# A change to a kernel

A Trainium2 kernel in Tile for eight cores. Each change is traced through the code before it is run; then its result is given, and at the end why.

## The inputs

From the reference program:

~~~python
kernel_name = 'mk_seq_preln_d1_jaxref_r8_ccb9d7'
~~~

The reference program's inputs, by name, type and shape, before any split over the cores:

~~~text
L0_attn_x: bfloat16 [4, 256, 256]
L0_attn_wq: bfloat16 [2048, 256]
L0_attn_wk: bfloat16 [512, 256]
L0_attn_wv: bfloat16 [512, 256]
L0_attn_wo: bfloat16 [256, 2048]
L0_ffn_W1: bfloat16 [1024, 256]
L0_ffn_W2: bfloat16 [256, 1024]
L0_ffn_W3: bfloat16 [1024, 256]
~~~

## The kernel

This version passes the check below.

~~~python
import itertools
import numpy as np
import ml_dtypes
import concourse.bass as bass
from concourse import mybir
BF = mybir.dt.bfloat16
F32 = mybir.dt.float32
AF = mybir.ActivationFunctionType
ALU = mybir.AluOpType
def input_shard_spec():
    g = ("core_b", "hbm")
    every = ("core_a", "core_b", "hbm")
    return {
        "L0_attn_x": ("core_a", None, None),
        "L0_attn_wq": (g, None),
        "L0_attn_wk": (g, None),
        "L0_attn_wv": (g, None),
        "L0_attn_wo": (None, g),
        "L0_ffn_W1": (every, None),
        "L0_ffn_W2": (every, None),
        "L0_ffn_W3": (every, None),
    }
def _hadamard(n):
    h = np.ones((1, 1), np.float32)
    while h.shape[0] < n:
        h = np.block([[h, h], [h, -h]])
    return h
def _constants():
    bf = ml_dtypes.bfloat16
    c = {}
    pos = np.arange(256, dtype=np.float64)
    inv = 1.0 / 10000.0 ** (np.arange(0, 128, 2, dtype=np.float64) / 128)
    ang = np.concatenate([inv, inv])[:, None] * pos[None, :]
    c["trig"] = np.concatenate([np.cos(ang), np.sin(ang)], axis=1)
    h8 = _hadamard(8)
    mix = np.zeros((32, 4, 2, 8, 32), np.float32)
    for g in range(2):
        for al in range(4):
            for a in range(8):
                mix[:, al, g, a, :] = h8[a, 2 * al + g] * np.eye(32) / 32.0
    fold = np.zeros((128, 144), np.float32)
    for r in range(8):
        for p in range(16):
            fold[16 * r + p, 32 * (r // 4) + p + 16] = 1.0
    c["late"] = np.concatenate([mix.reshape(128, 512), _hadamard(128), fold], axis=1)
    diff = pos[None, :] - pos[:128, None]
    masks = np.zeros((8, 128, 1026), np.float64)
    for core in range(8):
        for h in range(4):
            lam = 2.0 ** (-8.0 * (4 * (core % 4) + h + 1) / 16)
            masks[core, :, 256 * h:256 * h + 256] = np.where(diff >= 0, np.exp(-lam * np.maximum(diff, 0)), 0.0)
        if core % 4 == 0:
            masks[core, :, 1024:1026] = 1.0
    c["mask"] = masks
    return {k: np.ascontiguousarray(v).astype(bf) for k, v in c.items()}
def kernel(tc, ins, outs):
    nc = tc.nc
    consts = {k: nc.inline_tensor(v, name="kc_" + k) for k, v in _constants().items()}
    pid = nc.sync.partition_id()
    groups = [list(range(8))]
    x_in = ins["L0_attn_x"]
    out_rows = outs[0].rearrange("b s d -> (b s) d")
    with (
        tc.sbuf_pool(name="sb", bufs=1) as sb,
        tc.psum_pool(name="ps", bufs=1) as ps,
    ):
        def S(shape, dt, name):
            return sb.tile(shape, dt, name=name)
        ring = itertools.cycle(range(6))
        def P(shape, dt, name, bank=None):
            bank = next(ring) if bank is None else bank
            return ps.tile(shape, dt, name=name, tag=f"bank{bank}", bufs=1)
        x_sb = [S([128, 2, 256], BF, f"x_sb{b}") for b in range(2)]
        xs = [S([128, 2, 256], BF, f"xs{b}") for b in range(2)]
        part = [S([128, 2, 256], BF, f"part{b}") for b in range(2)]
        parts = [S([128, 2, 256], BF, f"parts{b}") for b in range(2)]
        fino = [S([64, 256], BF, f"fino{b}") for b in range(2)]
        fin = [S([128, 4, 256], BF, f"fin{b}") for b in range(2)]
        ident_t = S([128, 128], BF, "ident")
        ident = ident_t[:]
        trig_t = S([128, 2, 256], BF, "trig")
        trig = trig_t[:]
        late = S([128, 784], BF, "late")
        mix = late[:, 0:512].rearrange("p (g c) -> p g c", g=2)
        had = late[:, 512:640]
        fold = late[:, 640:784]
        core_t = S([128, 1026], BF, "core_t")
        mask = core_t[:, 0:1024].rearrange("p (h c) -> p h c", h=4)
        share = core_t[:, 1024:1025].rearrange("p (a c) -> p a c", a=1)
        wq = S([128, 4, 256], BF, "wq")
        wk = S([128, 256], BF, "wk")
        wv = S([128, 256], BF, "wv")
        wo = S([128, 2, 512], BF, "wo")
        w1 = S([128, 256], BF, "w1")
        w3 = S([128, 256], BF, "w3")
        w2 = S([128, 2, 128], BF, "w2")
        agi = S([128, 512], BF, "agi")
        ag = S([128, 8, 512], BF, "ag")
        ag2 = S([128, 8, 256], BF, "ag2")
        hid = [S([128, 8, 128], BF, f"hid{b}") for b in range(2)]
        xc2 = [S([128, 256], BF, f"xc2{b}") for b in range(2)]
        dg = [S([128, 64], BF, f"dg{b}") for b in range(2)]
        agi2 = S([128, 256], BF, "agi2")
        half = S([128, 4], F32, "half")
        warm = S([128, 512], BF, "warm")
        wqT = S([128, 2, 4, 128], BF, "wqT")
        wkT = S([128, 2, 128], BF, "wkT")
        wvT = S([128, 2, 128], BF, "wvT")
        woT = S([128, 4, 256], BF, "woT")
        xnT = S([128, 2, 512], BF, "xnT")
        ET = mybir.EngineType
        with (
            tc.collective(
                replica_groups=groups, shared_outs=[t[:] for t in (ag, ag2, *parts, *fin)], sems=11
            ) as cc,
            tc.manual_schedule(engines={ET.PE, ET.Activation, ET.DVE, ET.Pool, ET.SP}),
        ):
            sems = iter(cc.sems)
            def send(dst, src, **kw):
                sem = next(sems)
                inc = cc.remote_dma_broadcast_einops(dst, src, remote_sem=sem, **kw)
                cc.wait_inc(sem, inc, acquire=[dst])
            nc.scalar.preload_act_table_set("sqrt_and_others")
            nc.vector.memset(warm[:], 0.0)
            nc.vector.memset(half[:], -0.5)
            nc.sync.dma_start(out=x_sb[0][:], in_=x_in[0].rearrange("(h p) d -> p h d", p=128))
            nc.sync.dma_start(out=wk[:], in_=ins["L0_attn_wk"][:, :])
            wq_in = ins["L0_attn_wq"].rearrange("(h e) d -> e h d", e=128)
            for hp in range(2):
                nc.sync.dma_start(out=wq[:, 2 * hp:2 * hp + 2], in_=wq_in[:, 2 * hp:2 * hp + 2])
            nc.sync.dma_start(out=x_sb[1][:], in_=x_in[1].rearrange("(h p) d -> p h d", p=128))
            nc.sync.dma_start(out=wv[:], in_=ins["L0_attn_wv"][:, :])
            nc.sync.dma_start(out=trig_t[:], in_=consts["trig"].rearrange("p (c i) -> p c i", c=2))
            nc.sync.dma_start(
                out=core_t[:], in_=consts["mask"][bass.ds(pid, 1)].rearrange("o p c -> (o p) c")
            )
            nc.gpsimd.memset(ident, 1.0)
            nc.gpsimd.affine_select(
                out=ident, in_=ident, pattern=[[-1, 128]], compare_op=ALU.is_equal, fill=0.0, base=0,
                channel_multiplier=1,
            )
            nc.gpsimd.dma_start(out=w1[:], in_=ins["L0_ffn_W1"][:, :])
            nc.gpsimd.dma_start(out=w3[:], in_=ins["L0_ffn_W3"][:, :])
            nc.gpsimd.dma_start(
                out=w2[:], in_=ins["L0_ffn_W2"].rearrange("d (a g p) -> (d a) g p", g=2, p=128)
            )
            nc.gpsimd.dma_start(out=late[:], in_=consts["late"][:, :])
            for b in range(2):
                nc.gpsimd.memset(xc2[b][64:128], 0.0)
                nc.gpsimd.memset(dg[b][64:128], 0.0)
                nc.gpsimd.memset(hid[b][:, :, 64:128], 0.0)
            nc.sync.dma_start(out=wo[:], in_=ins["L0_attn_wo"].rearrange("(k p) e -> p k e", p=128))
            spin_t = P([128, 512], F32, "spin", bank=6)
            def spin(n, cols=512):
                for _ in range(n):
                    nc.tensor.matmul(spin_t[:, 0:cols], warm[:, 0:128], warm[:, 0:cols], start=True, stop=True)
            mv_t = S([128, 4, 2], F32, "mv")
            ve_t, rs_t, rsq_t = [S([128, 4], F32, n) for n in ("ve", "rs", "rsq")]
            ln = []
            for b in range(2):
                two = slice(2 * b, 2 * b + 2)
                ln.append(dict(
                    st=S([128, 2, 6], F32, f"st{b}"), mv=mv_t[:, two], rs=rs_t[:, two], rs2=rsq_t[:, two],
                    xn=S([128, 2, 256], BF, f"xn{b}"), nm=S([128, 1], F32, f"nm{b}"),
                ))
            def ln1_stats(b, hs=(0, 1)):
                t = ln[b]
                for h in hs:
                    nc.vector.bn_stats(out=t["st"][:, h, :], in_=x_sb[b][:, h, :])
            def ln1_aggr(b, h):
                t = ln[b]
                nc.vector.bn_aggr(out=t["mv"][:, h, :], in_=t["st"][:, h, :])
            def ln1_mean(b):
                junk = S([128, 256], BF, f"junk{b}")
                nc.scalar.activation(
                    junk[:], x_sb[b][:, 1, :], AF.Identity, scale=-1.0 / 256, accum_out=ln[b]["nm"][:]
                )
            def ln1_scales():
                nc.gpsimd.tensor_scalar(out=ve_t[:], in0=mv_t[:, :, 1], scalar1=1e-5, scalar2=None, op0=ALU.add)
                nc.gpsimd.tensor_tensor(out=rs_t[:], in0=ve_t[:], in1=half[:], op=ALU.pow)
                nc.gpsimd.tensor_tensor(out=rsq_t[:], in0=rs_t[:], in1=rs_t[:], op=ALU.mult)
            def ln1_center(b):
                t = ln[b]
                nc.vector.tensor_scalar(
                    out=t["xn"][:, 0, :], in0=x_sb[b][:, 0, :], scalar1=t["mv"][:, 0, 0:1], scalar2=None,
                    op0=ALU.subtract,
                )
                mean, op = (t["nm"][:], ALU.add) if b == 0 else (t["mv"][:, 1, 0:1], ALU.subtract)
                nc.vector.tensor_scalar(
                    out=t["xn"][:, 1, :], in0=x_sb[b][:, 1, :], scalar1=mean, scalar2=None, op0=op
                )
            def x_transpose(b, pX):
                for h in range(2):
                    for dh in range(2):
                        nc.tensor.transpose(
                            pX[dh][:, 128 * h:128 * h + 128], ln[b]["xn"][:, h, 128 * dh:128 * dh + 128], ident
                        )
            kr = [S([128, 2, 256], BF, f"kr{b}") for b in range(2)]
            qr = [S([128, 2, 4, 256], BF, f"qr{b}") for b in range(2)]
            kk = [S([128, 2, 256], BF, f"kk{b}") for b in range(2)]
            qq = [S([128, 4, 256], BF, f"qq{b}") for b in range(2)]
            v = [S([128, 2, 128], BF, f"v{b}") for b in range(2)]
            def proj_k(b):
                pk = P([128, 256], F32, f"pk{b}")
                for dh in range(2):
                    nc.tensor.matmul(
                        pk[:], wkT[:, dh], xnT[:, dh, 256 * b:256 * b + 256], start=dh == 0, stop=dh == 1
                    )
                nc.scalar.copy(kk[b][:, 0], pk[:])
                nc.scalar.copy(kk[b][0:64, 1], pk[64:128])
                nc.scalar.mul(kk[b][64:128, 1], pk[0:64], -1.0)
            def proj_q(b, hp):
                proj_q_out(b, hp, proj_q_mm(b, hp))
            def proj_q_mm(b, hp):
                pq = P([128, 2, 256], F32, f"pq{b}{hp}")
                for u in range(2):
                    for dh in range(2):
                        nc.tensor.matmul(
                            pq[:, u], wqT[:, dh, 2 * hp + u], xnT[:, dh, 256 * b:256 * b + 256],
                            start=dh == 0, stop=dh == 1,
                        )
                return pq
            def proj_q_out(b, hp, pq):
                nc.scalar.copy(qq[b][:, 2 * hp:2 * hp + 2], pq[:])
            def proj_v(b):
                pv = P([128, 2, 128], F32, f"pv{b}")
                for jt in range(2):
                    for dh in range(2):
                        c = 256 * b + 128 * jt
                        nc.tensor.matmul(
                            pv[:, jt], xnT[:, dh, c:c + 128], wvT[:, dh], start=dh == 0, stop=dh == 1
                        )
                return pv
            def proj_v_out(b, pv):
                for jt in range(2):
                    nc.scalar.mul(v[b][:, jt], pv[:, jt], ln[b]["rs2"][:, jt:jt + 1])
            def rope_k(b):
                kc = S([128, 2, 256], BF, f"kc{b}")
                ks = S([128, 2, 256], BF, f"ks{b}")
                for n, dst in ((0, kc), (1, ks)):
                    nc.vector.tensor_tensor(
                        out=dst[:], in0=kk[b][:], in1=trig[:, n:n + 1, :].to_broadcast([128, 2, 256]), op=ALU.mult
                    )
                nc.vector.tensor_tensor(out=kr[b][:, 0], in0=kc[:, 0], in1=ks[:, 1], op=ALU.subtract)
                nc.vector.tensor_tensor(out=kr[b][:, 1], in0=kc[:, 1], in1=ks[:, 0], op=ALU.add)
            def rope_q(b, hp, n, eng):
                u = slice(2 * hp, 2 * hp + 2)
                eng.tensor_tensor(
                    out=qr[b][:, n, u], in0=qq[b][:, u], in1=trig[:, n:n + 1, :].to_broadcast([128, 2, 256]),
                    op=ALU.mult,
                )
            p0 = [S([128, 4, 256], BF, f"p0{b}") for b in range(2)]
            p1 = [S([128, 4, 128], BF, f"p1{b}") for b in range(2)]
            oT = [S([128, 4, 256], BF, f"oT{b}") for b in range(2)]
            s0 = {}
            def scores_mm(b, hp, bank=None):
                u = slice(2 * hp, 2 * hp + 2)
                s0[b, hp] = P([128, 2, 256], F32, f"s0{b}{hp}", bank=bank)
                for n in range(2):
                    nc.tensor.matmul(s0[b, hp][:], kr[b][:, n, 0:128], qr[b][:, n, u], start=n == 0, stop=n == 1)
            def scores_mask(b, hp):
                u = slice(2 * hp, 2 * hp + 2)
                nc.vector.tensor_tensor(out=p0[b][:, u], in0=s0[b, hp][:], in1=mask[:, u], op=ALU.mult)
            def scores_late(b):
                s1 = P([128, 4, 128], F32, f"s1{b}")
                for n in range(2):
                    nc.tensor.matmul(
                        s1[:], kr[b][:, n, 128:256], qr[b][:, n, :, 128:256], start=n == 0, stop=n == 1
                    )
                if b == 0:
                    s1c = S([128, 4, 128], BF, f"s1c{b}")
                    nc.scalar.copy(s1c[:], s1[:])
                    return lambda: nc.gpsimd.tensor_tensor(out=p1[b][:], in0=s1c[:], in1=mask[:, :, 0:128], op=ALU.mult)
                else:
                    nc.vector.tensor_tensor(out=p1[b][:], in0=s1[:], in1=mask[:, :, 0:128], op=ALU.mult)
            po = {}
            def values_a(b):
                for hp in range(2):
                    po[b, hp] = P([128, 2, 256], F32, f"po{b}{hp}")
                    nc.tensor.matmul(
                        po[b, hp][:], v[b][:, 0], p0[b][:, 2 * hp:2 * hp + 2], start=True, stop=False
                    )
            def values_b(b):
                for hp in range(2):
                    nc.tensor.matmul(
                        po[b, hp][:, :, 128:256], v[b][:, 1], p1[b][:, 2 * hp:2 * hp + 2], start=False, stop=True
                    )
                nc.scalar.copy(oT[b][:, 0:2], po[b, 0][:])
                nc.vector.tensor_copy(oT[b][:, 2:4], po[b, 1][:])
            def out_proj(b, t):
                py = P([128, 256], F32, f"py{b}{t}")
                for h in range(4):
                    nc.tensor.matmul(
                        py[:], oT[b][:, h, 128 * t:128 * t + 128], woT[:, h], start=h == 0, stop=h == 3
                    )
                nc.vector.scalar_tensor_tensor(
                    out=part[b][:, t], in0=py[:], scalar=ln[b]["rs"][:, t:t + 1], in1=xs[b][:, t],
                    op0=ALU.mult, op1=ALU.add,
                )
            def exchange(b, ts):
                lo, hi = ts[0], ts[-1] + 1
                send(
                    parts[b][:, lo:hi].rearrange("p t f -> p (t f)"),
                    part[b][:, lo:hi].rearrange("p t f -> p (t f)"),
                    rearrange="R (S p) f -> S (R p) f",
                )
            w2v = ag2[:].rearrange("p r (a d) -> p r a d", a=8)
            xn2T = [S([128, 2, 64], BF, f"xn2T{b}") for b in range(2)]
            px = [None, None]
            gates = {}
            def fold_in(b):
                px[b] = P([128, 256], F32, f"px{b}", bank=tail["px"][b])
                for t in range(2):
                    nc.tensor.matmul(
                        px[b][:], fold[:, 16 - 16 * t:144 - 16 * t], parts[b][:, t], start=t == 0, stop=t == 1
                    )
            ln2_t = []
            for b in range(2):
                ln2_t.append((
                    S([64, 6], F32, f"st2{b}"), S([64, 2], F32, f"mv2{b}"), S([64, 1], F32, f"rv2{b}"),
                    xc2[b], dg[b],
                ))
            def ln2_stats(b):
                nc.vector.bn_stats(out=ln2_t[b][0][:], in_=px[b][0:64])
            def ln2_aggr(b):
                nc.vector.bn_aggr(out=ln2_t[b][1][:], in_=ln2_t[b][0][:])
            def ln2_recip(b):
                _, mv2, rv2, _, _ = ln2_t[b]
                nc.vector.tensor_scalar(out=rv2[:], in0=mv2[:, 1:2], scalar1=1e-5, scalar2=None, op0=ALU.add)
                if b == 0:
                    nc.vector.reciprocal(rv2[:], rv2[:])
                else:
                    nc.gpsimd.tensor_tensor(out=rv2[:], in0=rv2[:], in1=half[0:64, 0:1], op=ALU.pow)
            def ln2_center(b):
                _, mv2, _, xc2, _ = ln2_t[b]
                if b == 0:
                    nc.scalar.activation(xc2[0:64], px[b][0:64], AF.Identity, bias=mv2[:, 0:1], scale=-1.0)
                else:
                    nc.vector.tensor_scalar(
                        out=xc2[0:64], in0=px[b][0:64], scalar1=mv2[:, 0:1], scalar2=None, op0=ALU.subtract
                    )
            def ln2_diag(b):
                _, _, rv2, _, dg = ln2_t[b]
                if b == 0:
                    nc.scalar.activation(dg[0:64], ident[0:64, 0:64], AF.Sqrt, scale=rv2[:])
                else:
                    nc.vector.tensor_scalar(
                        out=dg[0:64], in0=ident[0:64, 0:64], scalar1=rv2[:], scalar2=None, op0=ALU.mult
                    )
            def ln2_turn(b):
                _, _, _, xc2, dg = ln2_t[b]
                if "pN" not in gates:
                    gates["pN"] = P([128, 2, 2, 64], F32, "pN", bank=tail["pN"])
                pN = gates["pN"]
                for dh in range(2):
                    nc.tensor.matmul(
                        pN[:, b, dh], xc2[:, 128 * dh:128 * dh + 128], dg[:], start=True, stop=True
                    )
                if b == 0:
                    nc.vector.tensor_scalar(
                        out=xn2T[b][:], in0=pN[:, b], scalar1=-1.0, scalar2=None, op0=ALU.mult
                    )
                else:
                    nc.vector.tensor_copy(xn2T[b][:], pN[:, b])
            def ffn_up(b, n, some=range(8)):
                if (b, n) not in gates:
                    gates[b, n] = P([128, 8, 64], F32, f"pg{b}{n}", bank=tail["pg"][b][n])
                for a in some:
                    for dh in range(2):
                        c = 256 * n + 128 * dh
                        nc.tensor.matmul(
                            gates[b, n][:, a], ag[:, a, c:c + 128], xn2T[b][:, dh], start=dh == 0, stop=dh == 1
                        )
            def ffn_mix(b):
                pg, pl = gates[b, 0], gates[b, 1]
                sg = S([128, 8, 64], BF, f"sg{b}")
                nc.scalar.activation(sg[:], pg[:], AF.Silu)
                nc.vector.tensor_tensor(out=hid[b][:, :, 0:64], in0=sg[:], in1=pl[:], op=ALU.mult)
            pf = {}
            def residual(b, c):
                pf[b, c] = P([128, 4, 32], F32, f"pf{b}{c}", bank=tail["pf"][b][c])
                for t in range(2):
                    nc.tensor.matmul(
                        pf[b, c][:].rearrange("p r d -> p (r d)"), fold[:, 16 - 16 * t:144 - 16 * t],
                        parts[b][:, t, 128 * c:128 * c + 128], start=t == 0, stop=False,
                    )
            def ffn_down(b, c):
                cols = slice(128 * c, 128 * c + 128)
                for a in range(8):
                    nc.tensor.matmul(
                        pf[b, c][:], hid[b][:, a], w2v[:, 4 * c:4 * c + 4, a, :], start=False, stop=a == 7
                    )
                nc.scalar.copy(fino[b][:, cols], pf[b, c][0:64].rearrange("p r d -> p (r d)"))
                send(
                    fin[b][:, :, cols], fino[b][:, cols],
                    repeat="R (t p) f -> S (R p) t f", sizes={"t": 4, "p": 16},
                )
            def store(b):
                for pair in range(2):
                    base = 512 * pair + 256 * b
                    nc.sync.dma_start(
                        out=out_rows[base:base + 256].rearrange("(h p) d -> p h d", p=128),
                        in_=fin[b][:, 2 * pair:2 * pair + 2],
                    )
            spin(5)
            ln1_mean(0)
            ln1_stats(0, [0])
            ln1_aggr(0, 0)
            ln1_center(0)
            pK = P([128, 2, 128], BF, "pK")
            for dh in range(2):
                nc.tensor.transpose(pK[:, dh, :], wk[:, 128 * dh:128 * dh + 128], ident)
            nc.scalar.copy(wkT[:], pK[:])
            pX = [P([128, 256], BF, f"pX0{dh}") for dh in range(2)]
            x_transpose(0, pX)
            ln1_stats(0, [1])
            nc.scalar.copy(xnT[:, 0, 0:256], pX[0][:])
            nc.vector.tensor_copy(xnT[:, 1, 0:256], pX[1][:])
            ln1_stats(1)
            pT = [P([128, 2, 2, 128], BF, f"pT{hp}") for hp in range(2)]
            def turn_wq(hp):
                for dh in range(2):
                    for u in range(2):
                        nc.tensor.transpose(
                            pT[hp][:, dh, u, :], wq[:, 2 * hp + u, 128 * dh:128 * dh + 128], ident
                        )
            turn_wq(0)
            nc.scalar.copy(wqT[:, :, 0:2], pT[0][:])
            proj_k(0)
            ln1_aggr(1, 0)
            ln1_aggr(1, 1)
            ln1_aggr(0, 1)
            ln1_center(1)
            turn_wq(1)
            pq00 = proj_q_mm(0, 0)
            pX1 = P([128, 2, 256], BF, "pX1")
            x_transpose(1, [pX1[:, 0], pX1[:, 1]])
            nc.scalar.copy(xnT[:, :, 256:512], pX1[:])
            nc.vector.tensor_copy(wqT[:, :, 2:4], pT[1][:])
            pVW = P([128, 6, 128], BF, "pVW", bank=7)
            def turn_ffn(w, at):
                for dh in range(2):
                    nc.tensor.transpose(pVW[:, at + dh], w[:, 128 * dh:128 * dh + 128], ident)
            turn_ffn(wv, 0)
            proj_q_out(0, 0, pq00)
            proj_q(0, 1)
            turn_ffn(w1, 2)
            turn_ffn(w3, 4)
            proj_k(1)
            proj_q(1, 0)
            proj_q(1, 1)
            ln1_scales()
            rope_k(0)
            rope_q(0, 0, 0, nc.vector)
            rope_q(0, 0, 1, nc.vector)
            rope_q(0, 1, 0, nc.vector)
            rope_q(0, 1, 1, nc.gpsimd)
            scores_mm(0, 0)
            nc.scalar.copy(wvT[:], pVW[:, 0:2])
            pO = P([128, 4, 2, 128], BF, "pO", bank=6)
            for h in range(4):
                for k in range(2):
                    nc.tensor.transpose(pO[:, h, k], wo[:, k, 128 * h:128 * h + 128], ident)
            nc.scalar.copy(agi[:], pVW[:, 2:6].rearrange("p a c -> p (a c)"))
            scores_mm(0, 1)
            rope_k(1)
            rope_q(1, 0, 0, nc.vector)
            rope_q(1, 1, 0, nc.vector)
            scores_mask(0, 0)
            rope_q(1, 0, 1, nc.gpsimd)
            late0_mask = scores_late(0)
            pv0 = proj_v(0)
            rope_q(1, 1, 1, nc.gpsimd)
            scores_mm(1, 0)
            pv1 = proj_v(1)
            send(ag[:], agi[:], repeat="R p f -> S p R f")
            late0_mask()
            proj_v_out(0, pv0)
            scores_mask(0, 1)
            scores_mm(1, 1, bank=7)
            proj_v_out(1, pv1)
            scores_mask(1, 0)
            scores_mask(1, 1)
            for b in range(2):
                nc.gpsimd.tensor_tensor(
                    out=xs[b][:], in0=x_sb[b][:], in1=share.to_broadcast([128, 2, 256]), op=ALU.mult
                )
            scores_late(1)
            values_a(0)
            nc.scalar.copy(woT[:, 0:2], pO[:, 0:2].rearrange("p h k c -> p h (k c)"))
            nc.scalar.copy(woT[:, 2:4], pO[:, 2:4].rearrange("p h k c -> p h (k c)"))
            values_b(0)
            values_a(1)
            values_b(1)
            y = [next(ring) for _ in range(6)]
            tail = dict(px=y[0:2], pN=y[2], pf=[[6, 7], y[3:5]], pg=[[y[5], y[0]], [y[1], y[2]]])
            out_proj(0, 0)
            exchange(0, [0])
            out_proj(0, 1)
            exchange(0, [1])
            out_proj(1, 0)
            exchange(1, [0])
            out_proj(1, 1)
            exchange(1, [1])
            pM = P([128, 256], F32, "pM", bank=y[4])
            for g in range(2):
                nc.tensor.matmul(pM[:], w2[:, g], mix[:, g], start=g == 0, stop=g == 1)
            wm = S([128, 256], BF, "wm")
            nc.scalar.copy(wm[:], pM[:])
            spin_t = P([128, 512], F32, "spin2", bank=y[5])
            spin(1)
            fold_in(0)
            ln2_stats(0)
            ln2_aggr(0)
            ln2_center(0)
            ln2_recip(0)
            ln2_diag(0)
            pH = P([128, 256], F32, "pH", bank=y[5])
            nc.tensor.matmul(pH[:], had, wm[:], start=True, stop=True)
            nc.scalar.copy(agi2[:], pH[:])
            send(ag2[:], agi2[:], repeat="R p f -> S p R f")
            fold_in(1)
            ln2_stats(1)
            ln2_aggr(1)
            ln2_recip(1)
            nc.scalar.preload_act_table_set("silu_and_others")
            for b in range(2):
                for c in range(2):
                    residual(b, c)
            ln2_turn(0)
            ln2_center(1)
            ln2_diag(1)
            ffn_up(0, 0)
            ln2_turn(1)
            ffn_up(0, 1)
            ffn_up(1, 0)
            ffn_up(1, 1)
            ffn_mix(0)
            ffn_mix(1)
            for b in range(2):
                for c in range(2):
                    ffn_down(b, c)
                store(b)
~~~

## The check

Each version is built for the chip and then run in the instruction-level simulator with its race detector on. The run must end, and the outputs must be finite and agree with the reference within bounds. A version can fail by a data race, a semaphore race, a deadlock, NaN or inf, wrong values, a read of memory that it has not written, or a refusal by the build. The simulator fills memory that was never written with NaN and refuses most reads of bytes that still belong to an earlier tile. Tile gives a tile its slot at its first write; tiles of one tag take their slots in the order in which the code first writes them, while other ready work may be reordered; a deadlock over slots is found when the kernel is built.

## Change 1, to the kernel above

~~~diff
--- before.py
+++ after.py
@@ -42,15 +42,13 @@
     for r in range(8):
         for p in range(16):
             fold[16 * r + p, 32 * (r // 4) + p + 16] = 1.0
-    c["late"] = np.concatenate([mix.reshape(128, 512), _hadamard(128), fold], axis=1)
+    c["late"] = np.concatenate([mix.reshape(128, 512), _hadamard(128), fold, fold / 4.0], axis=1)
     diff = pos[None, :] - pos[:128, None]
-    masks = np.zeros((8, 128, 1026), np.float64)
+    masks = np.zeros((8, 128, 1024), np.float64)
     for core in range(8):
         for h in range(4):
             lam = 2.0 ** (-8.0 * (4 * (core % 4) + h + 1) / 16)
             masks[core, :, 256 * h:256 * h + 256] = np.where(diff >= 0, np.exp(-lam * np.maximum(diff, 0)), 0.0)
-        if core % 4 == 0:
-            masks[core, :, 1024:1026] = 1.0
     c["mask"] = masks
     return {k: np.ascontiguousarray(v).astype(bf) for k, v in c.items()}
 def kernel(tc, ins, outs):
@@ -71,7 +69,7 @@
             bank = next(ring) if bank is None else bank
             return ps.tile(shape, dt, name=name, tag=f"bank{bank}", bufs=1)
         x_sb = [S([128, 2, 256], BF, f"x_sb{b}") for b in range(2)]
-        xs = [S([128, 2, 256], BF, f"xs{b}") for b in range(2)]
+        xp = [S([128, 2, 256], BF, f"xp{b}") for b in range(2)]
         part = [S([128, 2, 256], BF, f"part{b}") for b in range(2)]
         parts = [S([128, 2, 256], BF, f"parts{b}") for b in range(2)]
         fino = [S([64, 256], BF, f"fino{b}") for b in range(2)]
@@ -80,13 +78,13 @@
         ident = ident_t[:]
         trig_t = S([128, 2, 256], BF, "trig")
         trig = trig_t[:]
-        late = S([128, 784], BF, "late")
+        late = S([128, 928], BF, "late")
         mix = late[:, 0:512].rearrange("p (g c) -> p g c", g=2)
         had = late[:, 512:640]
         fold = late[:, 640:784]
-        core_t = S([128, 1026], BF, "core_t")
-        mask = core_t[:, 0:1024].rearrange("p (h c) -> p h c", h=4)
-        share = core_t[:, 1024:1025].rearrange("p (a c) -> p a c", a=1)
+        fold4 = late[:, 784:928]
+        core_t = S([128, 1024], BF, "core_t")
+        mask = core_t[:].rearrange("p (h c) -> p h c", h=4)
         wq = S([128, 4, 256], BF, "wq")
         wk = S([128, 256], BF, "wk")
         wv = S([128, 256], BF, "wv")
@@ -111,7 +109,7 @@
         ET = mybir.EngineType
         with (
             tc.collective(
-                replica_groups=groups, shared_outs=[t[:] for t in (ag, ag2, *parts, *fin)], sems=11
+                replica_groups=groups, shared_outs=[t[:] for t in (ag, ag2, *xp, *parts, *fin)], sems=8
             ) as cc,
             tc.manual_schedule(engines={ET.PE, ET.Activation, ET.DVE, ET.Pool, ET.SP}),
         ):
@@ -120,6 +118,13 @@
                 sem = next(sems)
                 inc = cc.remote_dma_broadcast_einops(dst, src, remote_sem=sem, **kw)
                 cc.wait_inc(sem, inc, acquire=[dst])
+            pending = {}
+            def send_piece(key, dst, piece, src, last, **kw):
+                if key not in pending:
+                    pending[key] = [next(sems), 0]
+                pending[key][1] += cc.remote_dma_broadcast_einops(piece, src, remote_sem=pending[key][0], **kw)
+                if last:
+                    cc.wait_inc(*pending[key], acquire=[dst])
             nc.scalar.preload_act_table_set("sqrt_and_others")
             nc.vector.memset(warm[:], 0.0)
             nc.vector.memset(half[:], -0.5)
@@ -293,26 +298,30 @@
                     nc.tensor.matmul(
                         py[:], oT[b][:, h, 128 * t:128 * t + 128], woT[:, h], start=h == 0, stop=h == 3
                     )
-                nc.vector.scalar_tensor_tensor(
-                    out=part[b][:, t], in0=py[:], scalar=ln[b]["rs"][:, t:t + 1], in1=xs[b][:, t],
-                    op0=ALU.mult, op1=ALU.add,
-                )
-            def exchange(b, ts):
-                lo, hi = ts[0], ts[-1] + 1
-                send(
-                    parts[b][:, lo:hi].rearrange("p t f -> p (t f)"),
-                    part[b][:, lo:hi].rearrange("p t f -> p (t f)"),
+                rs = ln[b]["rs"][:, t:t + 1]
+                if t == 0:
+                    nc.vector.tensor_scalar(out=part[b][:, t], in0=py[:], scalar1=rs, scalar2=None, op0=ALU.mult)
+                else:
+                    nc.scalar.mul(part[b][:, t], py[:], rs)
+            def exchange(b, t):
+                send_piece(
+                    ("parts", b), parts[b][:], parts[b][:, t], part[b][:, t], t == 1,
                     rearrange="R (S p) f -> S (R p) f",
                 )
             w2v = ag2[:].rearrange("p r (a d) -> p r a d", a=8)
             xn2T = [S([128, 2, 64], BF, f"xn2T{b}") for b in range(2)]
             px = [None, None]
             gates = {}
-            def fold_in(b):
+            def fold_x(b):
                 px[b] = P([128, 256], F32, f"px{b}", bank=tail["px"][b])
                 for t in range(2):
                     nc.tensor.matmul(
-                        px[b][:], fold[:, 16 - 16 * t:144 - 16 * t], parts[b][:, t], start=t == 0, stop=t == 1
+                        px[b][:], fold4[:, 16 - 16 * t:144 - 16 * t], xp[b][:, t], start=t == 0, stop=False
+                    )
+            def fold_in(b):
+                for t in range(2):
+                    nc.tensor.matmul(
+                        px[b][:], fold[:, 16 - 16 * t:144 - 16 * t], parts[b][:, t], start=False, stop=t == 1
                     )
             ln2_t = []
             for b in range(2):
@@ -376,23 +385,18 @@
                 sg = S([128, 8, 64], BF, f"sg{b}")
                 nc.scalar.activation(sg[:], pg[:], AF.Silu)
                 nc.vector.tensor_tensor(out=hid[b][:, :, 0:64], in0=sg[:], in1=pl[:], op=ALU.mult)
-            pf = {}
-            def residual(b, c):
-                pf[b, c] = P([128, 4, 32], F32, f"pf{b}{c}", bank=tail["pf"][b][c])
-                for t in range(2):
-                    nc.tensor.matmul(
-                        pf[b, c][:].rearrange("p r d -> p (r d)"), fold[:, 16 - 16 * t:144 - 16 * t],
-                        parts[b][:, t, 128 * c:128 * c + 128], start=t == 0, stop=False,
-                    )
             def ffn_down(b, c):
+                pf = P([128, 4, 32], F32, f"pf{b}{c}", bank=tail["pf"][b][c])
                 cols = slice(128 * c, 128 * c + 128)
                 for a in range(8):
                     nc.tensor.matmul(
-                        pf[b, c][:], hid[b][:, a], w2v[:, 4 * c:4 * c + 4, a, :], start=False, stop=a == 7
-                    )
-                nc.scalar.copy(fino[b][:, cols], pf[b, c][0:64].rearrange("p r d -> p (r d)"))
-                send(
-                    fin[b][:, :, cols], fino[b][:, cols],
+                        pf[:], hid[b][:, a], w2v[:, 4 * c:4 * c + 4, a, :], start=a == 0, stop=a == 7
+                    )
+                nc.vector.tensor_tensor(
+                    out=fino[b][:, cols], in0=pf[0:64].rearrange("p r d -> p (r d)"), in1=px[b][0:64, cols], op=ALU.add
+                )
+                send_piece(
+                    ("fin", b), fin[b][:], fin[b][:, :, cols], fino[b][:, cols], c == 1,
                     repeat="R (t p) f -> S (R p) t f", sizes={"t": 4, "p": 16},
                 )
             def store(b):
@@ -414,6 +418,7 @@
             pX = [P([128, 256], BF, f"pX0{dh}") for dh in range(2)]
             x_transpose(0, pX)
             ln1_stats(0, [1])
+            ln1_aggr(0, 1)
             nc.scalar.copy(xnT[:, 0, 0:256], pX[0][:])
             nc.vector.tensor_copy(xnT[:, 1, 0:256], pX[1][:])
             ln1_stats(1)
@@ -429,7 +434,6 @@
             proj_k(0)
             ln1_aggr(1, 0)
             ln1_aggr(1, 1)
-            ln1_aggr(0, 1)
             ln1_center(1)
             turn_wq(1)
             pq00 = proj_q_mm(0, 0)
@@ -450,6 +454,8 @@
             proj_q(1, 0)
             proj_q(1, 1)
             ln1_scales()
+            for b in range(2):
+                send(xp[b][:], x_sb[b][:], rearrange="R (S p) t f -> S (R p) t f")
             rope_k(0)
             rope_q(0, 0, 0, nc.vector)
             rope_q(0, 0, 1, nc.vector)
@@ -481,10 +487,6 @@
             proj_v_out(1, pv1)
             scores_mask(1, 0)
             scores_mask(1, 1)
-            for b in range(2):
-                nc.gpsimd.tensor_tensor(
-                    out=xs[b][:], in0=x_sb[b][:], in1=share.to_broadcast([128, 2, 256]), op=ALU.mult
-                )
             scores_late(1)
             values_a(0)
             nc.scalar.copy(woT[:, 0:2], pO[:, 0:2].rearrange("p h k c -> p h (k c)"))
@@ -493,29 +495,31 @@
             values_a(1)
             values_b(1)
             y = [next(ring) for _ in range(6)]
-            tail = dict(px=y[0:2], pN=y[2], pf=[[6, 7], y[3:5]], pg=[[y[5], y[0]], [y[1], y[2]]])
+            tail = dict(
+                px=[y[0], y[1]], pN=y[2], pg=[[y[3], y[4]], [y[5], 6]], pf=[[7, y[3]], [y[4], y[2]]],
+            )
             out_proj(0, 0)
-            exchange(0, [0])
+            exchange(0, 0)
             out_proj(0, 1)
-            exchange(0, [1])
+            exchange(0, 1)
             out_proj(1, 0)
-            exchange(1, [0])
+            exchange(1, 0)
             out_proj(1, 1)
-            exchange(1, [1])
-            pM = P([128, 256], F32, "pM", bank=y[4])
-            for g in range(2):
-                nc.tensor.matmul(pM[:], w2[:, g], mix[:, g], start=g == 0, stop=g == 1)
-            wm = S([128, 256], BF, "wm")
-            nc.scalar.copy(wm[:], pM[:])
-            spin_t = P([128, 512], F32, "spin2", bank=y[5])
-            spin(1)
+            exchange(1, 1)
+            fold_x(0)
             fold_in(0)
             ln2_stats(0)
             ln2_aggr(0)
             ln2_center(0)
             ln2_recip(0)
             ln2_diag(0)
-            pH = P([128, 256], F32, "pH", bank=y[5])
+            pM = P([128, 256], F32, "pM", bank=7)
+            for g in range(2):
+                nc.tensor.matmul(pM[:], w2[:, g], mix[:, g], start=g == 0, stop=g == 1)
+            wm = S([128, 256], BF, "wm")
+            nc.vector.tensor_copy(wm[:], pM[:])
+            fold_x(1)
+            pH = P([128, 256], F32, "pH", bank=6)
             nc.tensor.matmul(pH[:], had, wm[:], start=True, stop=True)
             nc.scalar.copy(agi2[:], pH[:])
             send(ag2[:], agi2[:], repeat="R p f -> S p R f")
@@ -524,9 +528,6 @@
             ln2_aggr(1)
             ln2_recip(1)
             nc.scalar.preload_act_table_set("silu_and_others")
-            for b in range(2):
-                for c in range(2):
-                    residual(b, c)
             ln2_turn(0)
             ln2_center(1)
             ln2_diag(1)
~~~

### Trace

1. The hunks in order.
 - `_constants`: `late` gains `fold / 4.0` (784 to 928 columns); `mask` loses its two share columns.
 - `xs` becomes `xp`; `fold4` is added and `share` dropped.
 - `shared_outs` gains `*xp`; `sems` goes 11 to 8; `send_piece` puts two broadcasts on one semaphore.
 - `out_proj`: a plain scale, on VectorE for t=0 and ScalarE for t=1.
 - `fold_in` splits into `fold_x` (opens) and `fold_in` (closes).
 - `residual` goes; `ffn_down` starts its own group, then adds `px[b]` on VectorE.
 - `ln1_aggr(0, 1)` moves earlier; two `xp` sends come after `ln1_scales()`; the Pool `xs` loop goes.
 - `tail` is reassigned; `pM` goes to bank 7, `pH` to bank 6, the `wm` copy to VectorE; `spin2` goes.

2. Constants. The widths are 512+128+144+144 = 928, so `fold4 = late[:, 784:928]` has 144 columns. `fold4[:, 16 - 16 * t:144 - 16 * t]` takes 16:144 for t=0 and 0:128 for t=1, 128 columns each. The mask is 1024 wide in both the array and `core_t`. The late DMA fills all 928 columns before any use. This closes.

3. Does the new residual carry the right rows? `"R (S p) t f -> S (R p) t f"` leaves sender R's 16 rows at partitions 16R..16R+15. `fold` sends row 16r+p to output 32*(r//4)+p+16t: for t=0, rank 0 to rows 0-15 and rank 4 to 32-47; for t=1, rank 7 to 48-63. Four ranks of one `core_a` group hold the same x, and 4 × x/4 = x, with 1/4 exact in bf16. Earlier only `core % 4 == 0` contributed x, so the sum is equivalent. The value of `px[b]` rows 0-63 is attention plus x.

4. Semaphore count. Before: `ag` 1, exchanges 4, `ag2` 1, `fin` 4, which is 10 of 11, one spare. After: `xp` 2, `ag` 1, `parts` 2, `ag2` 1, `fin` 2, exactly 8. `next(sems)` is drawn eight times from a stated eight, so nothing printed shows a shortage.

5. Can a shared semaphore release a reader early? For `("parts", 0)`, t=0 stores `[sem, 0]` and adds inc; t=1 adds the second inc, and `cc.wait_inc(*pending[key], acquire=[dst])` waits for the total with `dst = parts[b][:]`. The Trainium skill's DMA page warns that an intermediate count does not say which bytes landed. Here the only wait needs every increment of both pieces, so no partial count satisfies it. `fin` does the same over c=0,1, and `store(b)` follows c=1.

6. `xp` ownership. Only the broadcasts write `xp`, `acquire` covers the whole tile, and `fold_x` reads it much later. The source `x_sb` is loaded at the start and never rewritten. The `xs` reads vanish with their producer.

7. `ln1_aggr(0, 1)` now sits after `ln1_stats(0, [1])`, which writes `st[:, 1]`; `ln1_center(0)` takes half 1's mean from `nm`, so it does not depend on the move. It closes.

8. `out_proj`. `nc.scalar.mul(part[b][:, t], py[:], rs)` reads one PSUM tensor, with an fp32 `[128,1]` scale from SBUF. The VectorE form likewise has one PSUM tensor. Both are legal, and the two t slices are disjoint.

9. Banks. `py00..py11` take y0..y3. `px0` on y0 and `px1` on y1 follow `py00`, `py01`.
 - Bank 7: `s011`, then `pM`, then `pf00`; `scores_mask(1, 1)` reads `s011` first and the `wm` copy reads `pM`.
 - Bank 6: `pO`, then `pH`, then `pg11`; the `woT` and `agi2` copies precede.
 - y3: `py11`, `pg00`, `pf01`. y4: `pg01`, `pf10`. y5: `pg10`. y2: `py10`, `pN`, `pf11`.
 Both `ffn_mix` calls precede the first `ffn_down`, so the gates are consumed. `px` keeps y0 and y1 to the end, and no later tile asks for them. No slot cycle appears.

10. Accumulation. `fold_x(b)` has start at t=0, then False; `fold_in(b)` is False, with stop at t=1. Between `fold_x(1)` and `fold_in(1)` only `pH` (bank 6) is written by TensorE, so no `first_mm` clears y1. `ffn_down` now has `start=a == 0`, so dropping `residual` leaves no stale start. This closes.

11. Is the new add in `ffn_down` legal? The instruction is `nc.vector.tensor_tensor(out=fino[b][:, cols], in0=pf[0:64]..., in1=px[b][0:64, cols], op=ALU.add)`. `pf` comes from `P(...)`, hence PSUM (bank 7 for b=0, c=0). `px[b]` also comes from `P(...)` in `fold_x`, hence PSUM (y0). No SBUF copy of `px` exists: `xc2` holds only the centred values, and for b=0 negated.

12. The Trainium skill's PSUM page says a VectorE instruction may take at most one tensor input from PSUM; given two, trn2 reads the second as zeros and reports no error. By contrast `ffn_mix` first puts `pg` into SBUF `sg`, so its multiply has one PSUM input. Here the second operand is the entire residual.

13. Following it through: b=0, c=0 gives fino = pf + 0; c=1 likewise; b=1 the same. All four calls lose x plus attention, whatever the schedule. `fin` then carries only the FFN term, finite but lacking the residual. The shapes match ([64,128] each) and no printed builder check refuses the operands, so the documented effect is wrong numbers, though a build that enforces the rule would stop sooner.

14. Weighing: collectives, banks and accumulation groups hold. The two-PSUM add is on every path. The forecast is finite but wrong output, with refusal by the build as the chief alternative.

Verdict before the run: it gives wrong values (chance of passing: 23 in 100).

### Result

The version was refused by the build.

~~~text
AssertionError: tensor_tensor: in0 and in1 cannot both be in PSUM; an instruction reads at most one non-scalar input from PSUM (copy one to SBUF first)
~~~

## Trying a fix

Step 11 found this fault and step 12 gave its rule: the message's `in0` is `pf` and its `in1` is `px[b][0:64, cols]`, both in PSUM. Step 13 expected zeros, but the build refuses. An fp32 SBUF copy of `px[b]` must feed the add.

~~~diff
--- before.py
+++ after.py
@@ -394,5 +394,5 @@
                     )
                 nc.vector.tensor_tensor(
-                    out=fino[b][:, cols], in0=pf[0:64].rearrange("p r d -> p (r d)"), in1=px[b][0:64, cols], op=ALU.add
+                    out=fino[b][:, cols], in0=pf[0:64].rearrange("p r d -> p (r d)"), in1=xr[b][:, cols], op=ALU.add
                 )
                 send_piece(
@@ -532,4 +532,7 @@
             ln2_center(1)
             ln2_diag(1)
+            xr = [S([64, 256], F32, f"xr{b}") for b in range(2)]
+            for b in range(2):
+                nc.scalar.copy(xr[b][:], px[b][0:64])
             ffn_up(0, 0)
             ln2_turn(1)
~~~

The add then has one PSUM input, `pf`, and one SBUF input, `xr[b]`. Both copies follow `fold_in(0)` and `fold_in(1)` in the code, so they take the finished fp32 sums, and `px` has no later tile on its banks. The two tiles add 2 KiB per partition. The remaining risk is in what the refusal hid: the `xp` sends, and two broadcasts sharing one semaphore, whose only wait asks for the total. The arithmetic of both looks sound. Chance of passing: 84 in 100.

The patched version passed the check.

The run confirms that with `xr[b]` the build accepts the add and the check passes; the patched version was not run on a chip. The patch cures the fault and keeps the late residual add and the shared semaphores. The words "must feed the add" before the run were too strict: the message asks only that one of the two inputs be copied to SBUF, and a copy of `pf` would also meet that. It costs two F32 tiles and two ScalarE copies, queued before both `Silu` activations. The code shows no other VectorE instruction with two PSUM tensor inputs. No run tested each hunk of the change alone.

## Why change 1 failed

A VectorE instruction may take at most one tensor input from PSUM. The Trainium skill's PSUM page states this limit, and the build enforces it. In the passing kernel the matmuls of `residual` accumulated the residual into `pf`, and `nc.scalar.copy` took that one PSUM tensor out, so the case never arose.

On a chip. The build refuses this version, so no program exists and nothing reaches a chip.

The trace in hindsight. Steps 11 and 12 hold and decide the case. Step 13 went wrong: "no printed builder check refuses the operands, so the documented effect is wrong numbers". It took the absence of a printed check as evidence that the operand pair builds, and step 14 ranked wrong values above a refusal by the build. The operands' memory spaces are known when the instruction is created, so the build can refuse the pair before any numerical result. The outcome of step 13, a second input read as zeros, was not run.

Step 5 speaks of when the wait is satisfied. `cc.wait_inc` itself holds nothing; this core's later accesses to `parts[b]` or `fin[b]` wait for the total of both pieces. Its conclusion stands, and the patched version passed with these shared semaphores.

To carry over. When a change replaces accumulation in PSUM by a VectorE `tensor_tensor`, trace both tensor inputs to their pools; if both are PSUM tiles, expect the build to refuse the instruction.
